# A change to a kernel

A Trainium2 kernel in raw Bass. Each change is traced through the code before it is run; then its result is given, and at the end why.

## The inputs

From the reference program:

~~~python
kernel_name = 'mk_xattn_ffn_d1_seqx_r4_e438a9'
~~~

The reference program's inputs, by name, type and shape:

~~~text
x: float32 [8, 512, 256]
ctx_1024: float32 [8, 512, 256]
L0_xattn_Wq: float32 [256, 256]
L0_xattn_bq: float32 [256]
L0_xattn_Wk: float32 [256, 256]
L0_xattn_bk: float32 [256]
L0_xattn_Wv: float32 [256, 256]
L0_xattn_bv: float32 [256]
L0_xattn_gamma: float32 [256]
L0_xattn_beta: float32 [256]
L0_ffn_gate_w: float32 [8, 256]
L0_ffn_expert_w: float32 [8, 256, 256]
~~~

## The kernel

This version passes the check below. Parts that the changes do not touch are left out, as marked.

~~~python
from contextlib import ExitStack
import concourse.bass as bass
from concourse import mybir
P = 128
F32 = mybir.dt.float32
F32R = mybir.dt.float32r
BF16 = mybir.dt.bfloat16
ALU = mybir.AluOpType
ACT = mybir.ActivationFunctionType
AX_X = mybir.AxisListType.X
H = 16
EPS = 1e-5
Q_BLOCKS = (1, 0, 1, 0, 0, 2)
K_BLOCKS = (0, 1, 1, 0, 2, 0)
Q_STORED = (1, 0, 2)
K_STORED = (2, 0, 1, 0)
Q_PAIRS = (0, 0, 1)
K_PAIRS = (1, 2, 0)
NBLK = len(Q_BLOCKS)
def xattn_ffn_kernel(nc: bass.Bass, x, ctxT, WqT, bq, WkT, bk, WvT, bv, gamma, beta, gateT, expertT, identity_in, out):
    B, S, D = x.shape
    DH = D // H
    TT = S // P
    KC = D // P
    E = gateT.shape[1]
    HG = 4
    NG = H // HG
    GALL = B * NG
    HH = H // KC
    ROWS = NBLK * DH
    SROWS = ROWS + 3
    NT = B * TT
    LOADS = 16
    with ExitStack() as ctx:
        def sb(name, shape, dt=F32):
            return ctx.enter_context(nc.sbuf_tensor(name, shape, dt))
        def sem(name):
            return ctx.enter_context(nc.semaphore(name))
# ... lines 39 to 44 left out
        bias_v = sb("bias_v", [P, D])
# ... lines 46 to 52 left out
        NE = E * D
        v_offset = nc.sbuf_base + (-nc.sbuf_base) % 32
        v_flat = sb("v_all", [P, 2 * KC * NE])
        v_all = v_flat[:, 0:B * TT * D].rearrange("p (b t d) -> p b t d", b=B, t=TT)
# ... lines 57 to 68 left out
        zT = sb("zT", [P, 2, S])
# ... lines 70 to 81 left out
        ps = ctx.enter_context(nc.psum_tensor("ps", [P, 8, 512], F32))
        off = [0]
        def take(n):
            off[0] += n
            return work[:, off[0] - n:off[0]]
        x_in = [take(TT * D).rearrange("p (t d) -> p t d", t=TT) for _ in range(2)]
        ctx_in = [take(KC * S).rearrange("p (c s) -> p c s", c=KC) for _ in range(2)]
        def over_work(name, shape):
            n = shape[0] * shape[1]
            take(n)
            return nc.alloc_sbuf_tensor_at(name, [P] + shape, F32R, offset=work_offset + 4 * (off[0] - n))[:, :, :]
# ... lines 93 to 115 left out
        even = [k_free[:, i * D:(i + 1) * D] for i in (0, 1)]
        odd = [k_free[:, i * D:(i + 1) * D] for i in (2, 3)]
        result = [k_free[:, i * D:(i + 1) * D] for i in (4, 5)]
# ... lines 119 to 125 left out
        op_scr = nc.dram_tensor("op_scr", [B, 2, KC, len(K_STORED) * DH, HH * S], BF16, kind="Internal").ap()
        sh_scr = nc.dram_tensor("sh_scr", [2, 3, P, 32], BF16, kind="Internal").ap()
# ... lines 128 to 137 left out
        bias_v_in = sem("bias_v_in")
# ... lines 139 to 153 left out
        xn_kept = sem("xn_kept")
        xT_ready = sem("xT_ready")
        xnT_high = sem("xnT_high")
        xnT_low = sem("xnT_low")
        k_ready = sem("k_ready")
        v_ready = sem("v_ready")
        q_ready = sem("q_ready")
        hi_done = [sem("hi_q"), sem("hi_k")]
        rest_done = [sem("rest_q"), sem("rest_k")]
        mid_done = [sem("mid_q"), sem("mid_k")]
        lo_done = [sem("lo_q"), sem("lo_k")]
        v_done = sem("v_done")
        op_stored = [[sem(f"{s}_stored{j}") for j in range(2)] for s in "qk"]
        STORES = (len(Q_STORED) * LOADS, len(K_STORED) * LOADS)
        op_loaded = [sem(f"op_loaded{g}") for g in range(NG)]
        OP_LOADS = (len(Q_PAIRS) + len(K_PAIRS)) * LOADS
        scores_ready = sem("scores_ready")
        max_done = sem("max_done")
        maxT_ready = sem("maxT_ready")
        shift_set = sem("shift_set")
        sh_hi = sem("sh_hi")
        sh_rest = sem("sh_rest")
        sh_mid = sem("sh_mid")
        sh_lo = sem("sh_lo")
        sh_stored = sem("sh_stored")
# ... lines 179 to 181 left out
        v_aug_done = sem("v_aug_done")
        pv_done = sem("pv_done")
        zT_done = sem("zT_done")
        zt_done = sem("zt_done")
        recip_done = sem("recip_done")
        z_done = sem("z_done")
# ... lines 188 to 199 left out
        x1_done = sem("x1_done")
        xf_done = sem("xf_done")
        even_set = sem("even_set")
        xfT_ready = sem("xfT_ready")
        xfT_high = sem("xfT_high")
        xfT_whole = sem("xfT_whole")
        xfT_low = sem("xfT_low")
        gate_ready = sem("gate_ready")
        best_done = sem("best_done")
        expert_ready = sem("expert_ready")
        mix_done = sem("mix_done")
        scaled_done = sem("scaled_done")
        sum_done = sem("sum_done")
        out_stored = [sem(f"out_stored{j}") for j in range(2)]
        EARLY = 3
        MIX = E - 2
        block = ctx.enter_context(nc.Block())
        def carry_wait_dve():
            nc.vector.memset(tiny[:, 0:1], 0.0)
        known = lambda v: isinstance(v, int)
        ST_BANKS = (0, 1, 7)
        ST_BATCH = NG * HG * TT
        def st_bank(n):
            return ps[:, ST_BANKS[n % 3], :]
        def st_before(n):
            return n - 2 if n >= 3 else max(m for m in range(-ST_BATCH, 0) if (m + ST_BATCH) % 3 == n % 3) + 1
        def mx_bank(G, n):
            if known(G) and G == 0:
                first = 2 if n == 0 or n % 2 else 0
            else:
                first = 4 - 2 * (n % 2)
            return ps[:, first:first + 2, :]
        ZT_BANK = 6
        def for_batches(eng, body):
            body(0)
            with eng.Fori(1, B - 1) as b:
                body(b)
            body(B - 1)
        @block.sync
        def _(sp):
            def load_x(n, j):
                sp.dma_start(x_in[j], x_b[n]).then_inc(x_loaded[j], LOADS)
            def load_ctx(n, j):
                sp.dma_start(ctx_in[j], ctxT_b[n]).then_inc(ctx_loaded[j], LOADS)
            def over_rows(vector):
                return vector.rearrange("(a d) -> a d", a=1).broadcast_to([P, D])
# ... lines 246 to 250 left out
            sp.dma_start(wv, WvT.rearrange("(c p) o -> p c o", p=P)).then_inc(wv_in, LOADS)
            sp.dma_start(bias_v[:, :], over_rows(bv)).then_inc(bias_v_in, LOADS)
            sp.dma_start(wq, WqT.rearrange("(c p) o -> p c o", p=P)).then_inc(wq_in, LOADS)
            sp.dma_start(bias_q[:, :], bq).then_inc(bias_q_in, LOADS)
# ... lines 255 to 259 left out
            def store_parts(n, j, side):
                sp.wait_ge(lo_done[side], n + 1)
                sp.wait_ge(mid_done[side], n + 1)
                for i, part in reversed(list(enumerate((Q_STORED, K_STORED)[side]))):
                    sp.dma_start(op_scr[n, side, :, DH * i:DH * (i + 1), :].rearrange("m r (h s) -> (r h) m s", s=S),
                                 parts[j][:, side, part, :, :]).then_inc(op_stored[side][j], LOADS)
            def phase1(p):
                for j in range(2):
                    n = 2 * p + j
                    if not (known(n) and n + 2 >= B):
                        sp.wait_ge(ctx_high, n + 1)
                        sp.wait_ge(ctx_low, n + 1)
                        load_ctx(n + 2, j)
                        sp.wait_ge(xn_done, n + 1)
                        load_x(n + 2, j)
                    if not (known(n) and n == 0):
                        store_parts(n - 1, 1 - j, 0)
                    store_parts(n, j, 1)
                    if known(n) and n >= B - 2:
                        load_op(0, n - B + 3)
            def load_op(b, g):
                m, h0 = g * HG // HH, g * HG % HH
                for side, dst, pairs in ((0, q_op, Q_PAIRS), (1, k_op, K_PAIRS)):
                    for i, start in enumerate(pairs):
                        sp.dma_start(dst[2 * DH * i:2 * DH * (i + 1), HG * g:HG * (g + 1), :],
                                     op_scr[b, side, m, DH * start:DH * (start + 2), h0 * S:(h0 + HG) * S].rearrange(
                                         "r (h s) -> r h s", s=S)).then_inc(op_loaded[g], LOADS)
            def load_shift(G, g, store):
                if store:
                    sp.wait_ge(sh_lo, G + 1)
                    sp.wait_ge(sh_hi, G + 1)
                    sp.dma_start(sh_scr[g % 2].rearrange("a p q -> p a q"), shift_parts[:, g % 2, :, :]).then_inc(sh_stored, LOADS)
                    sp.wait_ge(sh_stored, LOADS * (G + 1))
                    for part in range(3):
                        sp.dma_start(q_op[ROWS + part:ROWS + part + 1, HG * g:HG * (g + 1), :].rearrange(
                                         "x h (t a r) -> x (h t) a r", a=4, r=32),
                                     sh_scr[g % 2, part:part + 1].rearrange("x (a c) r -> x c a r", a=4)[:, 0:HG * TT, :, :]
                                     ).then_inc(sh_loaded[g % 2], LOADS)
# ... lines 298 to 309 left out
            def phase2(b):
                if known(b) and b == B - 1:
                    sp.wait_ge(v_aug_done, NG * (B - 1))
                    sp.dma_start(experts, expertT.rearrange("(c p) n -> p c n", p=P)).then_inc(experts_in, LOADS)
                for g in range(NG):
                    G = NG * b + g
                    if not (known(G) and G + 3 >= GALL):
                        if not (known(G) and G == 0):
                            sp.wait_ge(st_ready, HG * TT * G)
                        load_op(b + (g + 3) // NG, (g + 3) % NG)
                    if not (known(G) and G + 1 >= GALL):
                        load_shift(G + 1, (g + 1) % NG, True)
            for_batches(sp, phase2)
            sp.wait_ge(st_ready, HG * TT * (GALL - 2))
            for j in range(2):
                sp.dma_start(x_res[j], x_t[j]).then_inc(x_res_in[j], LOADS)
            for j in range(2):
                sp.wait_ge(x1_done, j + 1)
                sp.dma_start(x_res[j], x_t[2 + j]).then_inc(x_res_in[j], LOADS)
            def phase3(pair, last):
                for j in range(2):
                    T = 2 * pair + j
                    if not last:
                        sp.wait_ge(x1_done, T + 3)
                        sp.dma_start(x_res[j], x_t[T + 4]).then_inc(x_res_in[j], LOADS)
                    sp.wait_ge(sum_done, 3 * (T + 1))
                    sp.dma_start(out_t[T], result[j]).then_inc(out_stored[j], LOADS)
            with sp.Fori(0, NT // 2 - 2) as pair:
                phase3(pair, False)
            phase3(NT // 2 - 2, True)
            phase3(NT // 2 - 1, True)
            for j in range(2):
                sp.wait_ge(out_stored[j], LOADS * (NT // 2))
        @block.gpsimd
        def _(pool):
            nc.gpsimd.memset(eps[:, :], EPS).then_inc(consts_set, 1)
            nc.gpsimd.memset(zeros[:, :], 0.0).then_inc(consts_set, 1)
            nc.gpsimd.memset(row_max[:, :, :], 0.0).then_inc(consts_set, 1)
            nc.gpsimd.memset(v_aug[:, :, :, :, :], 1.0).then_inc(consts_set, 1)
            for e in range(E):
                nc.gpsimd.memset(rank_weight[:, e:e + 1], float(E - e)).then_inc(consts_set, 1)
            pool.wait_ge(consts_set, 4 + E)
            def low_ctx(n, j, p):
                pool.wait_ge(ctx_loaded[j], LOADS * (p + 1))
                pool.wait_ge(ctx_high, n + 1)
                if not (known(n) and n < 2):
                    pool.wait_ge(v_ready, n - 1)
                nc.gpsimd.tensor_tensor(ctx_lo[j], ctx_in[j], ctx_hi[j].bitcast(F32), ALU.subtract).then_inc(ctx_low, 1)
            def low_shift(G, i):
                pool.wait_ge(sh_hi, G + 1)
                pool.wait_ge(shift_set, G + 1)
                nc.gpsimd.tensor_tensor(shift_rest[:, i, :], shift[:, i, :], shift_parts[:, i, 0, :],
                                        ALU.subtract).then_inc(sh_rest, 1)
                pool.wait_ge(sh_rest, G + 1)
                nc.gpsimd.tensor_tensor(shift_parts[:, i, 1, :], shift_rest[:, i, :], zeros[:, :], ALU.add).then_inc(sh_mid, 1)
                pool.wait_ge(sh_mid, G + 1)
                nc.gpsimd.tensor_tensor(shift_parts[:, i, 2, :], shift_rest[:, i, :], shift_parts[:, i, 1, :],
                                        ALU.subtract).then_inc(sh_lo, 1)
            def low_part(n, j, side):
                pool.wait_ge(mid_done[side], n + 1)
                pool.wait_ge(rest_done[side], KC * (n + 1))
                nc.gpsimd.tensor_tensor(parts[j][:, side, 2, :, :], rest[:, side, :, :], parts[j][:, side, 1, :, :],
                                        ALU.subtract).then_inc(lo_done[side], 1)
            pool.wait_ge(consts_set, 4 + E)
            for g in range(NG):
                nc.gpsimd.memset(k_op[ROWS:P, HG * g:HG * (g + 1), :], 1.0).then_inc(ones_set, 1)
            pool.wait_ge(ones_set, NG)
            def phase1(p):
                for j in range(2):
                    n = 2 * p + j
                    if not (known(n) and n + 1 >= B):
                        low_ctx(n + 1, 1 - j, p + j)
                    if not (known(n) and n == 0):
                        low_part(n - 1, 1 - j, 0)
                    low_part(n, j, 1)
            phase1(0)
            with pool.Fori(1, B // 2 - 1) as p:
                phase1(p)
            phase1(B // 2 - 1)
            low_shift(0, 0)
            low_part(B - 1, 1, 0)
            pool.wait_ge(v_done, B)
            pool.wait_ge(xn_kept, B)
            def add_z(G, tile, i):
                pool.wait_ge(recip_done, G + 1)
                nc.gpsimd.tensor_tensor(z_sb[:, i, :, :], zt[:, i, :, 0:DH],
                                        recip[:, i, :].rearrange("p (c a) -> p c a", a=1).broadcast_to([P, DH, DH]),
                                        ALU.mult).then_inc(z_done, 1)
                pool.wait_ge(z_done, G + 1)
                y = normed[:, tile, :].rearrange("p (c d) -> p c d", d=DH)
                nc.gpsimd.tensor_tensor(y, y, z_sb[:, i, :, :], ALU.add).then_inc(y_done, 1)
            def phase2(b):
                for g in range(NG):
                    G = NG * b + g
                    if not (known(G) and G < 2):
                        pool.wait_ge(pv_done, G - 1)
                    nc.gpsimd.tensor_copy(v_aug[:, g % 2, :, :, 0:DH],
                                          v_all[:, b, :, HG * DH * g:HG * DH * (g + 1)].rearrange("p t (h d) -> p t h d", d=DH)
                                          ).then_inc(v_aug_done, 1)
                    if not (known(G) and G + 1 >= GALL):
                        low_shift(G + 1, (g + 1) % 2)
                    if not (known(G) and G < 2):
                        add_z(G - 2, G - 2, g % 2)
            for_batches(pool, phase2)
            def start_sum(T, j):
                pool.wait_ge(xf_done, T + 1)
                if not (known(T) and T < 2):
                    pool.wait_ge(sum_done, 3 * (T - 1))
                nc.gpsimd.tensor_tensor(even[j], x1[j], xf[j], ALU.add).then_inc(even_set, 1)
            def make_x1(T, j, p):
                pool.wait_ge(u_done, T + 1)
                nc.gpsimd.tensor_tensor(u[j], u[j], gamma_bc[:, :], ALU.mult).then_inc(u_gamma, 1)
                pool.wait_ge(u_gamma, T + 1)
                nc.gpsimd.tensor_tensor(u[j], u[j], beta_bc[:, :], ALU.add).then_inc(u_beta, 1)
                pool.wait_ge(u_beta, T + 1)
                pool.wait_ge(x_res_in[j], LOADS * (p + 1))
                if not (known(T) and T < 2):
                    pool.wait_ge(xf_done, T - 1)
                nc.gpsimd.tensor_tensor(x1[j], u[j], x_res[j], ALU.add).then_inc(x1_done, 1)
            def finish_sum(T, j, p):
                pool.wait_ge(mix_done, MIX * (T + 1))
                nc.gpsimd.tensor_tensor(even[j], even[j], odd[j], ALU.add).then_inc(sum_done, 1)
                for e in range(2):
                    pool.wait_ge(scaled_done, 2 * T + e + 1)
                    pool.wait_ge(sum_done, 3 * T + e + 1)
                    if e == 1 and not (known(T) and T < 2):
                        pool.wait_ge(out_stored[j], LOADS * p)
                    nc.gpsimd.tensor_tensor((even, result)[e][j], even[j], scaled[j][:, e, :], ALU.add).then_inc(sum_done, 1)
            make_x1(0, 0, 0)
            make_x1(1, 1, 0)
            add_z(GALL - 2, GALL - 2, 0)
            start_sum(0, 0)
            make_x1(2, 0, 1)
            def phase3(p):
                for j in range(2):
                    T = 2 * p + j
                    if not (known(T) and T + 1 >= NT):
                        start_sum(T + 1, 1 - j)
                    if not (known(T) and T + 3 >= NT):
                        make_x1(T + 3, 1 - j, p + 1 + j)
                    if known(T) and T == 0:
                        add_z(GALL - 1, GALL - 1, 1)
                    finish_sum(T, j, p)
            phase3(0)
            with pool.Fori(1, NT // 2 - 2) as p:
                phase3(p)
            phase3(NT // 2 - 2)
            phase3(NT // 2 - 1)
        @block.scalar
        def _(act):
            act.wait_ge(consts_set, 1)
            def take_std(n, j):
                act.wait_ge(var_done, n + 1)
                nc.scalar.activation(std[:, j, :], mv[:, j, :, 1], ACT.Sqrt, bias=eps[:, 0:1]).then_inc(std_done, 1)
            def high_parts(n, j, p, side, ready, bank, bias):
                act.wait_ge(ready, n + 1)
                if not (known(p) and p == 0):
                    act.wait_ge(op_stored[side][j], STORES[side] * p)
                for m in range(KC):
                    nc.scalar.activation(parts[j][:, side, 0, m, :], ps[:, bank + m, :], ACT.Identity,
                                         bias=bias[:, m:m + 1]).then_inc(hi_done[side], 1)
            def middle_part(n, j, side):
                act.wait_ge(rest_done[side], KC * (n + 1))
                nc.scalar.activation(parts[j][:, side, 1, :, :], rest[:, side, :, :], ACT.Copy).then_inc(mid_done[side], 1)
            def high_shift(G, i):
                act.wait_ge(maxT_ready, G + 1)
                if not (known(G) and G < 2):
                    act.wait_ge(sh_stored, LOADS * (G - 1))
                nc.scalar.activation(shift_parts[:, i, 0, :], maxT[:, i, :], ACT.Copy, scale=-1.0).then_inc(sh_hi, 1)
                nc.scalar.activation(shift[:, i, :], maxT[:, i, :], ACT.Copy, scale=-1.0).then_inc(shift_set, 1)
            def high_ctx(n, j, p):
                act.wait_ge(ctx_loaded[j], LOADS * (p + 1))
                if not (known(n) and n < 2):
                    act.wait_ge(v_ready, n - 1)
                nc.scalar.activation(ctx_hi[j], ctx_in[j], ACT.Copy).then_inc(ctx_high, 1)
            nc.scalar.activation(std[:, 0, 0:1], eps[:, 0:1], ACT.Copy).then_inc(std_done, 1)
            act.wait_ge(wk_in, LOADS)
            nc.scalar.activation(wk_hi, wk, ACT.Copy).then_inc(w_high, 1)
            high_ctx(0, 0, 0)
            take_std(0, 0)
            act.wait_ge(wv_in, LOADS)
            nc.scalar.activation(wv_hi, wv, ACT.Copy).then_inc(w_high, 1)
            act.wait_ge(wq_in, LOADS)
            nc.scalar.activation(wq_hi, wq, ACT.Copy).then_inc(w_high, 1)
            act.wait_ge(bias_k_in, LOADS)
            act.wait_ge(bias_q_in, LOADS)
            def phase1(p):
                for j in range(2):
                    n = 2 * p + j
                    last = known(n) and n == B - 1
                    if not last:
                        high_ctx(n + 1, 1 - j, p + j)
                    high_parts(n, j, p, 1, k_ready, 4, bias_k)
                    act.wait_ge(xT_ready, n + 1)
                    nc.scalar.activation(xnT_hi, ps[:, 0:KC, :], ACT.Copy).then_inc(xnT_high, 1)
                    if not last:
                        take_std(n + 1, 1 - j)
                    if not (known(n) and n == 0):
                        middle_part(n - 1, 1 - j, 0)
                    middle_part(n, j, 1)
                    act.wait_ge(xn_done, n + 1)
                    nc.scalar.activation(normed[:, bass.ds(TT * n, TT), :], xn[j], ACT.Copy).then_inc(xn_kept, 1)
                    high_parts(n, j, p, 0, q_ready, 4 if last else 2, bias_q)
            phase1(0)
            with act.Fori(1, B // 2 - 1) as p:
                phase1(p)
            phase1(B // 2 - 1)
            middle_part(B - 1, 1, 0)
            high_shift(0, 0)
            def e_take_std(r, n=2):
                act.wait_ge(e_var, r + 1)
                if not (known(r) and r == 0):
                    act.wait_ge(e_rstd, r)
                nc.scalar.activation(std[:, 0, 0:n], mv[:, 0, 0:n, 1], ACT.Sqrt, bias=eps[:, 0:1]).then_inc(e_std, 1)
            def take_zT(G, i):
                act.wait_ge(pv_done, G + 1)
                if not (known(G) and G < 2):
                    act.wait_ge(zt_done, 2 * (G - 1))
                elif G == 0:
                    act.wait_ge(xn_kept, B)
                nc.scalar.activation(zT[:, i, :], ps[:, ZT_BANK, :], ACT.Copy).then_inc(zT_done, 1)
            def phase2(b):
                for g in range(NG):
                    G = NG * b + g
                    for h in range(HG):
                        for kt in range(TT):
                            n = HG * TT * G + TT * h + kt
                            act.wait_ge(st_ready, n + 1)
                            if h == 0 and kt == 0 and known(G) and G == 1:
                                for side in range(2):
                                    for j in range(2):
                                        act.wait_ge(op_stored[side][j], STORES[side] * (B // 2))
                            if h == 0 and kt == 0 and not (known(G) and G < 2):
                                act.wait_ge(pv_done, G - 1)
                            nc.scalar.activation(probs[:, g % 2, h, kt, :], st_bank(TT * (HG * g + h) + kt), ACT.Exp).then_inc(exp_done, 1)
                            if h == 1 and kt == 0 and not (known(G) and G + 1 >= GALL):
                                high_shift(G + 1, (g + 1) % 2)
                    if not (known(G) and G < 1):
                        take_zT(G - 1, (g + 1) % 2)
                    if known(G) and G == GALL - 3:
                        e_take_std(0, EARLY)
            for_batches(act, phase2)
            def take_xfT(T, j):
                act.wait_ge(xfT_ready, T + 1)
                if not (known(T) and T < 2):
                    act.wait_ge(expert_ready, (E // 2) * (T - 1))
                nc.scalar.activation(xfT[j], ps[:, 4, 0:D].rearrange("p (c s) -> p c s", c=KC), ACT.Copy).then_inc(xfT_whole, 1)
                act.wait_ge(xfT_whole, T + 1)
                nc.scalar.activation(xfT_hi[:, j, :, :], xfT[j], ACT.Copy).then_inc(xfT_high, 1)
            def scale_last(T, j):
                act.wait_ge(best_done, 4 * (T + 1))
                if not (known(T) and T < 2):
                    act.wait_ge(sum_done, 3 * (T - 1))
                act.wait_ge(expert_ready, (E // 2) * (T + 1))
                for e in range(2):
                    nc.scalar.activation(scaled[j][:, e, :], ps[:, E // 2 - 1, e * D:(e + 1) * D], ACT.Copy,
                                         scale=chosen[j][:, MIX + e:MIX + e + 1]).then_inc(scaled_done, 1)
            e_take_std(1)
            take_xfT(0, 0)
            take_zT(GALL - 1, 1)
            def phase3(p):
                for j in range(2):
                    T = 2 * p + j
                    if not (known(T) and T + 1 >= NT):
                        e_take_std(T + 2)
                        take_xfT(T + 1, 1 - j)
                    scale_last(T, j)
            phase3(0)
            with act.Fori(1, NT // 2 - 1) as p:
                phase3(p)
            phase3(NT // 2 - 1)
        @block.vector
        def _(dve):
            def batch_stats(n, j, p):
                dve.wait_ge(x_loaded[j], LOADS * (p + 1))
                for t in range(TT):
                    nc.vector.bn_stats(bn[:, j, t, :], x_in[j][:, t, :]).then_inc(stats_step, 1)
                dve.wait_ge(stats_step, TT * (n + 1))
                carry_wait_dve()
                for t in range(TT):
                    ins = nc.vector.bn_aggr(mv[:, j, t, :], bn[:, j, t, :])
                ins.then_inc(var_done, 1)
            def norm_batch(n, j):
                dve.wait_ge(std_done, n + 2)
                nc.vector.reciprocal(rstd[:, j, :], std[:, j, :]).then_inc(rstd_done, 1)
                dve.wait_ge(rstd_done, n + 1)
                dve.wait_ge(var_done, n + 1)
                if not (known(n) and n < 2):
                    dve.wait_ge(xT_ready, n - 1)
                    dve.wait_ge(xn_kept, n - 1)
                for t in range(TT):
                    ins = nc.vector.tensor_scalar(xn[j][:, t, :], x_in[j][:, t, :], mv[:, j, t, 0:1], rstd[:, j, t:t + 1],
                                                  ALU.subtract, ALU.mult)
                ins.then_inc(xn_done, 1)
            def take_rest(n, j, side, bank, bias):
                if not (known(n) and n == 0):
                    dve.wait_ge(lo_done[side], n)
                    dve.wait_ge(mid_done[side], n)
                for m in range(KC):
                    dve.wait_ge(hi_done[side], KC * n + m + 1)
                    nc.vector.scalar_tensor_tensor(rest[:, side, m, :], ps[:, bank + m, :], bias[:, m:m + 1],
                                                   parts[j][:, side, 0, m, :], ALU.add, ALU.subtract).then_inc(rest_done[side], 1)
            def row_maxima(G, i, unit):
                dve.wait_ge(scores_ready, 2 * HG * G + unit + 1)
                nc.vector.reduce_max(row_max[:, i, 2 * unit:2 * unit + 2], mx_bank(G, unit), AX_X).then_inc(max_done, 1)
            def transpose_max(G, i):
                dve.wait_ge(max_done, 2 * HG * (G + 1))
                if not (known(G) and G < 2):
                    dve.wait_ge(shift_set, G - 1)
                nc.vector.transpose(maxT[:, i, :], row_max[:, i, :]).then_inc(maxT_ready, 1)
            def low_weight(i, w, w_hi, w_lo):
                dve.wait_ge(w_high, i + 1)
                nc.vector.tensor_tensor(w_lo, w, w_hi.bitcast(F32), ALU.subtract).then_inc(w_low, 1)
# ... lines 623 to 630 left out
            dve.wait_ge(bias_k_in, LOADS)
            dve.wait_ge(bias_v_in, LOADS)
            dve.wait_ge(bias_q_in, LOADS)
            def phase1(p):
                for j in range(2):
                    n = 2 * p + j
                    last = known(n) and n == B - 1
                    def first_max(*units):
                        if last:
                            for unit in units:
                                row_maxima(0, 0, unit)
                    if last:
                        dve.wait_ge(consts_set, 4 + E)
                    else:
                        batch_stats(n + 1, 1 - j, p + j)
                    if not (known(n) and n == 0):
                        take_rest(n - 1, 1 - j, 0, 2, bias_q)
                    first_max(0)
                    take_rest(n, j, 1, 4, bias_k)
                    dve.wait_ge(xT_ready, n + 1)
                    dve.wait_ge(xnT_high, n + 1)
                    nc.vector.tensor_tensor(xnT_lo, ps[:, 0:KC, :], xnT_hi.bitcast(F32), ALU.subtract).then_inc(xnT_low, 1)
                    first_max(1)
                    if not last:
                        norm_batch(n + 1, 1 - j)
                    dve.wait_ge(v_ready, n + 1)
                    for i in range(2):
                        ins = nc.vector.tensor_tensor(v_all[:, n, 2 * i:2 * i + 2, :],
                                                      ps[:, 6 + i, :].rearrange("p (t d) -> p t d", t=2),
                                                      bias_v[:, :].rearrange("p (a d) -> p a d", a=1).broadcast_to([P, 2, D]), ALU.add)
                    ins.then_inc(v_done, 1)
                    first_max(2, 3, 4)
                    if last:
                        take_rest(n, j, 0, 4, bias_q)
                    first_max(*range(5, 2 * HG))
            phase1(0)
            with dve.Fori(1, B // 2 - 1) as p:
                phase1(p)
            phase1(B // 2 - 1)
            transpose_max(0, 0)
            def token_major(G, i, step):
                if step < 2:
                    if step == 0:
                        dve.wait_ge(zT_done, G + 1)
                        if not (known(G) and G < 2):
                            dve.wait_ge(z_done, G - 1)
                    half = slice(step * DH // 2, (step + 1) * DH // 2)
                    nc.vector.transpose(zt[:, i, half, :], zT[:, i, :].rearrange("p (a c) -> p c a", c=DH)[:, half]).then_inc(zt_done, 1)
                else:
                    dve.wait_ge(zt_done, 2 * (G + 1))
                    nc.vector.reciprocal(recip[:, i, :], zt[:, i, :, DH]).then_inc(recip_done, 1)
            def whole_token_major(G, i):
                for step in range(3):
                    token_major(G, i, step)
            for unit in range(2 * HG):
                row_maxima(1, 1, unit)
            source = {0: lambda T, j: normed[:, T, :], 1: lambda T, j: x1[j]}
            def gather_stats(slots, count):
                dve.wait_ge(e_stats, count)
                carry_wait_dve()
                for i in slots:
                    ins = nc.vector.bn_aggr(mv[:, 0, i, :], bn[:, 0, i, :])
                ins.then_inc(e_var, 1)
            def invert_std(r, n):
                dve.wait_ge(e_std, r + 1)
                nc.vector.reciprocal(rstd[:, 0, 0:n], std[:, 0, 0:n]).then_inc(e_rstd, 1)
            def apply_norm(i, T, j, slot):
                if i == 0:
                    if not (known(T) and T < 2):
                        dve.wait_ge(x1_done, T - 1)
                elif not (known(T) and T < 2):
                    dve.wait_ge(even_set, T - 1)
                    dve.wait_ge(xfT_ready, T - 1)
                nc.vector.tensor_scalar((u, xf)[i][j], source[i](T, j), mv[:, 0, slot, 0:1], rstd[:, 0, slot:slot + 1],
                                        ALU.subtract, ALU.mult).then_inc((u_done, xf_done)[i], 1)
            def two_norms(r, a, b, between):
                todo = [(i, t) for i, t in ((0, a), (1, b)) if t is not None]
                dve.wait_ge(x1_done, b[0] + 1)
                for i, t in todo:
                    nc.vector.bn_stats(bn[:, 0, i, :], source[i](*t)).then_inc(e_stats, 1)
                between[0]()
                gather_stats([i for i, _ in todo], NT + r if a is None else 2 * r + 2)
                between[1]()
                invert_std(r, 2)
                dve.wait_ge(e_rstd, r + 1)
                dve.wait_ge(e_var, r + 1)
                for i, t in reversed(todo):
                    apply_norm(i, *t, i)
            def phase2(b):
                for g in range(NG):
                    G = NG * b + g
                    for unit in range(2 * HG):
                        if not (known(G) and G + 2 >= GALL):
                            row_maxima(G + 2, g % 2, unit)
                        if unit == 0 and not (known(G) and G + 1 >= GALL):
                            transpose_max(G + 1, (g + 1) % 2)
                        if 2 <= unit <= 4 and not (known(G) and G < 2):
                            token_major(G - 2, g % 2, unit - 2)
                    if known(G) and G == GALL - 4:
                        dve.wait_ge(y_done, EARLY)
                        for T in range(EARLY):
                            nc.vector.bn_stats(bn[:, 0, T, :], normed[:, T, :]).then_inc(e_stats, 1)
                        gather_stats(range(EARLY), EARLY)
                    if known(G) and G == GALL - 2:
                        dve.wait_ge(experts_in, LOADS)
                        nc.vector.tensor_copy(experts_hi[:, :, :], experts).then_inc(experts_cut, 1)
                        invert_std(0, EARLY)
                        dve.wait_ge(e_rstd, 1)
                        dve.wait_ge(st_ready, HG * TT * (GALL - 2))
                        apply_norm(0, 0, 0, 0)
                        apply_norm(0, 1, 1, 1)
            for_batches(dve, phase2)
            dve.wait_ge(experts_cut, 1)
            dve.wait_ge(v_aug_done, GALL)
            nc.vector.tensor_tensor(experts_lo[:, :, :], experts, experts_hi[:, :, :].bitcast(F32), ALU.subtract).then_inc(experts_ready, 1)
            def choose(T, j, step):
                score = ps[:, 5, 0:E]
                if step == 0:
                    dve.wait_ge(gate_ready, T + 1)
                    nc.vector.reduce_max(best, score, AX_X).then_inc(best_done, 1)
                elif step == 1:
                    dve.wait_ge(best_done, 4 * T + 1)
                    nc.vector.scalar_tensor_tensor(tied, score, best, rank_weight[:, :], ALU.is_equal, ALU.mult).then_inc(best_done, 1)
                elif step == 2:
                    dve.wait_ge(best_done, 4 * T + 2)
                    nc.vector.reduce_max(first, tied, AX_X).then_inc(best_done, 1)
                else:
                    if not (known(T) and T < 2):
                        dve.wait_ge(scaled_done, 2 * (T - 1))
                    dve.wait_ge(best_done, 4 * T + 3)
                    nc.vector.tensor_scalar(chosen[j], rank_weight[:, :], first, None, ALU.is_equal).then_inc(best_done, 1)
            def mix(T, j, e):
                if e == 0:
                    dve.wait_ge(best_done, 4 * T + 4)
                    dve.wait_ge(even_set, T + 1)
                if e % 2 == 0:
                    dve.wait_ge(expert_ready, (E // 2) * T + e // 2 + 1)
                if e >= 2:
                    dve.wait_ge(mix_done, MIX * T + e - 1)
                out_e = ps[:, e // 2, (e % 2) * D:(e % 2 + 1) * D]
                if e == 1:
                    if not (known(T) and T < 2):
                        dve.wait_ge(sum_done, 3 * (T - 1))
                    nc.vector.tensor_scalar(odd[j], out_e, chosen[j][:, e:e + 1], None, ALU.mult).then_inc(mix_done, 1)
                else:
                    total = (even, odd)[e % 2][j]
                    nc.vector.scalar_tensor_tensor(total, out_e, chosen[j][:, e:e + 1], total, ALU.mult, ALU.add).then_inc(mix_done, 1)
            def low_xfT(T, j):
                dve.wait_ge(xfT_high, T + 1)
                if not (known(T) and T < 2):
                    dve.wait_ge(expert_ready, (E // 2) * (T - 1))
                nc.vector.tensor_tensor(xfT_lo[:, j, :, :], xfT[j],
                                        xfT_hi[:, j, :, :].bitcast(F32), ALU.subtract).then_inc(xfT_low, 1)
            apply_norm(0, 2, 0, 2)
            dve.wait_ge(x1_done, 1)
            nc.vector.bn_stats(bn[:, 0, 1, :], x1[0]).then_inc(e_stats, 1)
            gather_stats([1], EARLY + 1)
            whole_token_major(GALL - 2, 0)
            invert_std(1, 2)
            dve.wait_ge(e_rstd, 2)
            dve.wait_ge(e_var, 2)
            apply_norm(1, 0, 0, 1)
            low_xfT(0, 0)
            dve.wait_ge(y_done, GALL - 4)
            def phase3(p):
                for j in range(2):
                    T = 2 * p + j
                    def early():
                        choose(T, j, 0)
                        choose(T, j, 1)
                    def middle():
                        choose(T, j, 2)
                        choose(T, j, 3)
                    def late():
                        mix(T, j, 0)
                        mix(T, j, 1)
                    if known(T) and T + 1 >= NT:
                        early(), middle(), late()
                        for e in range(2, MIX):
                            mix(T, j, e)
                    else:
                        a = None if known(T) and T + 3 >= NT else (T + 3, 1 - j)
                        two_norms(T + 2, a, (T + 1, 1 - j), [early, middle])
                        late()
                        low_xfT(T + 1, 1 - j)
                        mix(T, j, 2)
                        mix(T, j, 3)
                        mix(T, j, 4)
                        mix(T, j, 5)
                    if known(T) and T == 0:
                        whole_token_major(GALL - 1, 1)
            phase3(0)
            dve.wait_ge(y_done, GALL)
            with dve.Fori(1, NT // 2 - 2) as p:
                phase3(p)
            phase3(NT // 2 - 2)
            phase3(NT // 2 - 1)
        @block.tensor
        def _(pe):
            def thirds(dst, pairs):
                for n, (l, r) in enumerate(pairs):
                    ins = nc.tensor.matmul(dst, l, r, start=(n == 0), stop=(n == len(pairs) - 1))
                return ins
            batch_of = {}
            def G_batch(G):
                return G // NG if known(G) else batch_of["b"]
            def G_pair(G):
                return G // 2 + 1 if known(G) else 2 * batch_of["b"] + batch_of["g"] // 2 + 1
            def score_unit(G, g, h, half):
                for qt in (2 * half, 2 * half + 1):
                    score(G, g, h, qt)
            def score(G, g, h, qt):
# ... lines 843 to 859 left out
                if qt % 2:
                    ins.then_inc(scores_ready, 1)
            def phase1(p):
                for j in range(2):
                    n = 2 * p + j
                    first = known(n) and n == 0
                    last = known(n) and n == B - 1
                    def first_max(*units):
                        if last:
                            for unit in units:
                                score_unit(0, 0, unit // 2, unit % 2)
                    if first:
                        pe.wait_ge(w_low, 1)
                        pe.wait_ge(w_high, 1)
                    pe.wait_ge(ctx_high, n + 1)
                    pe.wait_ge(ctx_low, n + 1)
                    if not first:
                        pe.wait_ge(rest_done[1], KC * n)
                    for m in range(KC):
                        cols = slice(m * P, (m + 1) * P)
                        ins = thirds(ps[:, 4 + m, :], [(w[:, c, cols], t[:, c, :]) for c in range(KC) for w, t in (
                            (wk_hi, ctx_hi[j]), (wk_lo, ctx_hi[j]), (wk_hi, ctx_lo[j]))])
                    ins.then_inc(k_ready, 1)
                    first_max(0)
                    if first:
                        pe.wait_ge(identity_loaded, LOADS)
                    pe.wait_ge(xn_done, n + 1)
                    if not first:
                        pe.wait_ge(xnT_low, n)
                    for t in range(TT):
                        for c in range(KC):
                            ins = nc.tensor.transpose(ps[:, c, t * P:(t + 1) * P], xn[j][:, t, c * P:(c + 1) * P], identity[:, :])
                    ins.then_inc(xT_ready, 1)
                    if first:
                        pe.wait_ge(w_low, 2)
                        pe.wait_ge(w_high, 2)
                    else:
                        pe.wait_ge(v_done, n)
                    for t in range(TT):
                        rows = slice(t * P, (t + 1) * P)
                        ins = thirds(ps[:, 6 + t // 2, (t % 2) * D:(t % 2 + 1) * D], [(x[:, c, rows], w[:, c, :]) for c in range(KC) for x, w in (
                            (ctx_hi[j], wv_hi), (ctx_lo[j], wv_hi), (ctx_hi[j], wv_lo))])
                    ins.then_inc(v_ready, 1)
                    first_max(1, 2, 3)
                    if first:
                        pe.wait_ge(w_low, 3)
                        pe.wait_ge(w_high, 3)
                    pe.wait_ge(xnT_high, n + 1)
                    pe.wait_ge(xnT_low, n + 1)
                    if last:
                        pe.wait_ge(rest_done[1], KC * B)
                    elif not first:
                        pe.wait_ge(rest_done[0], KC * n)
                    for m in range(KC):
                        cols = slice(m * P, (m + 1) * P)
                        ins = thirds(ps[:, (4 if last else 2) + m, :], [(w[:, c, cols], t[:, c, :]) for c in range(KC) for w, t in (
                            (wq_hi, xnT_hi), (wq_lo, xnT_hi), (wq_hi, xnT_lo))])
                    ins.then_inc(q_ready, 1)
                    first_max(*range(4, 2 * HG))
            phase1(0)
# ... lines 920 to 922 left out
            pe.wait_ge(rest_done[0], KC * B)
            pe.wait_ge(v_done, B)
            pe.wait_ge(xnT_low, B)
            pe.wait_ge(ones_set, NG)
            def shifted(G, g, h, kt):
                n = TT * (HG * g + h) + kt
                if h == 0 and kt == 0:
                    pe.wait_ge(sh_loaded[g % 2], 3 * LOADS * G_pair(G))
                if not (known(G) and TT * HG * G + TT * h + kt < 3):
                    pe.wait_ge(exp_done, ST_BATCH * G_batch(G) + st_before(n))
                hd = HG * g + h
                nc.tensor.matmul(st_bank(n), k_op[0:SROWS, hd, kt * P:(kt + 1) * P], q_op[0:SROWS, hd, :],
                                 start=True, stop=True).then_inc(st_ready, 1)
            def attend(G, i, kt):
                if kt == 0:
                    pe.wait_ge(v_aug_done, G + 1)
                    if not (known(G) and G == 0):
                        pe.wait_ge(zT_done, G)
                pe.wait_ge(exp_done, HG * TT * G + (HG - 1) * TT + kt + 1)
                for h in range(HG):
# ... lines 943 to 945 left out
                if kt == TT - 1:
                    ins.then_inc(pv_done, 1)
            for h in range(HG):
                for half in range(2):
                    score_unit(1, 1, h, half)
            def phase2(b):
                for g in range(NG):
                    G = NG * b + g
                    def mx(h, half, second):
                        if not (known(G) and G + 2 >= GALL):
                            batch_of["b"] = b + (g + 2) // NG
                            score(G + 2, (g + 2) % NG, h, 2 * half + second)
                    def st(h, kt):
                        batch_of["b"], batch_of["g"] = b, g
                        shifted(G, g, h, kt)
# ... lines 961 to 972 left out
            def transpose_xf(T, j):
                pe.wait_ge(xf_done, T + 1)
                if not (known(T) and T == 0):
                    pe.wait_ge(xfT_whole, T)
                for c in range(KC):
                    ins = nc.tensor.transpose(ps[:, 4, c * P:(c + 1) * P], xf[j][:, c * P:(c + 1) * P], identity[:, :])
                ins.then_inc(xfT_ready, 1)
            def halves(T, j, dst, cols):
                passes = [(l, r, c) for c in range(KC) for l, r in ((xfT_hi, experts_hi), (xfT_lo, experts_hi), (xfT_hi, experts_lo))]
                for n, (l, r, c) in enumerate(passes):
                    ins = nc.tensor.matmul(dst, l[:, j, c, :], r[:, c, cols], start=(n == 0), stop=(n == len(passes) - 1))
                return ins
            def gates(T, j):
                pe.wait_ge(xfT_whole, T + 1)
                if not (known(T) and T == 0):
                    pe.wait_ge(best_done, 4 * T)
                for c in range(KC):
                    ins = nc.tensor.matmul(ps[:, 5, 0:E], xfT[j][:, c, :], gate[:, c, :], start=(c == 0), stop=(c == KC - 1))
                ins.then_inc(gate_ready, 1)
            def expert_pair(T, j, i):
                if i == 0:
                    pe.wait_ge(xfT_high, T + 1)
                    pe.wait_ge(xfT_low, T + 1)
                if not (known(T) and T == 0):
                    if i < MIX // 2:
                        pe.wait_ge(mix_done, MIX * (T - 1) + 2 * i + 2)
                    else:
                        pe.wait_ge(scaled_done, 2 * T)
                halves(T, j, ps[:, i, :], slice(2 * D * i, 2 * D * (i + 1))).then_inc(expert_ready, 1)
            for kt in range(TT):
                if kt == TT - 1:
                    pe.wait_ge(max_done, 2 * HG * GALL)
                    transpose_xf(0, 0)
                attend(GALL - 1, 1, kt)
            pe.wait_ge(exp_done, HG * TT * GALL)
            pe.wait_ge(gate_in, LOADS)
            pe.wait_ge(experts_ready, 1)
            pe.wait_ge(experts_cut, 1)
            gates(0, 0)
            def phase3(p):
                for j in range(2):
                    T = 2 * p + j
                    more = not (known(T) and T + 1 >= NT)
                    for i in range(E // 2):
                        expert_pair(T, j, i)
                        if i == 1 and more:
                            transpose_xf(T + 1, 1 - j)
                    if more:
                        gates(T + 1, 1 - j)
# ... lines 1022 to 1025 left out
def kernel(x, ctx_1024, L0_xattn_Wq, L0_xattn_bq, L0_xattn_Wk, L0_xattn_bk, L0_xattn_Wv, L0_xattn_bv,
# ... lines 1027 to 1030 left out
    D = x.shape[-1]
# ... lines 1032 to 1051 left out
    args = [nc.dram_tensor(f"in_{k}", a.shape, mybir.dt.from_np(a.dtype), kind="ExternalInput").ap() for k, a in arrays.items()]
    out = nc.dram_tensor("out_0", x.shape, F32, kind="ExternalOutput").ap()
# ... lines 1054 to 1057 left out
~~~

## The check

Each version is built for the chip and then run in the instruction-level simulator with its race detector on. The run must end, and the outputs must be finite and agree with the reference within bounds. A version can fail by a data race, a semaphore race, a deadlock, NaN or inf, wrong values, a read of memory that it has not written, or a refusal by the build. The simulator fills memory that was never written with NaN and refuses most reads of bytes that still belong to an earlier tile. The race detector takes semaphore waits and drains, with what follows from them, as order. Queue order serves between TensorE's matmuls and transposes, except in the row-tile case below; on another engine it does not order a compute instruction's write after an earlier compute instruction's read, whatever the distance. It also counts as data races, when nothing orders them, two engines on one PSUM bank and 32-partition quadrant, reads included; two matmuls from different row tiles of one tiling mode into one bank and quadrant; and two Pool instructions in which different Q7 cores both read or both write the same 16 partitions, the cores being counted from each operand's start partition. A wait on an engine's compute instruction covers its earlier compute instructions. Most reads of SBUF or PSUM bytes last written under another tensor's name are refused, padding included.

## Change 1, to the kernel above

~~~diff
--- before.py
+++ after.py
@@ -163,6 +163,7 @@
         mid_done = [sem("mid_q"), sem("mid_k")]
         lo_done = [sem("lo_q"), sem("lo_k")]
         v_done = sem("v_done")
+        last_v_done = sem("last_v_done")
         op_stored = [[sem(f"{s}_stored{j}") for j in range(2)] for s in "qk"]
         STORES = (len(Q_STORED) * LOADS, len(K_STORED) * LOADS)
         op_loaded = [sem(f"op_loaded{g}") for g in range(NG)]
@@ -209,6 +210,7 @@
         expert_ready = sem("expert_ready")
         mix_done = sem("mix_done")
         scaled_done = sem("scaled_done")
+        last_sum_done = sem("last_sum_done")
         sum_done = sem("sum_done")
         out_stored = [sem(f"out_stored{j}") for j in range(2)]
         EARLY = 3
@@ -332,7 +334,10 @@
                     if not last:
                         sp.wait_ge(x1_done, T + 3)
                         sp.dma_start(x_res[j], x_t[T + 4]).then_inc(x_res_in[j], LOADS)
-                    sp.wait_ge(sum_done, 3 * (T + 1))
+                    if known(T) and T == NT - 1:
+                        sp.wait_ge(last_sum_done, 1)
+                    else:
+                        sp.wait_ge(sum_done, 3 * (T + 1))
                     sp.dma_start(out_t[T], result[j]).then_inc(out_stored[j], LOADS)
             with sp.Fori(0, NT // 2 - 2) as pair:
                 phase3(pair, False)
@@ -388,7 +393,11 @@
             phase1(B // 2 - 1)
             low_shift(0, 0)
             low_part(B - 1, 1, 0)
+            pool.wait_ge(bias_v_in, LOADS)
             pool.wait_ge(v_done, B)
+            nc.gpsimd.tensor_tensor(v_all[:, B - 1, :, :], v_all[:, B - 1, :, :],
+                                    bias_v[:, :].rearrange("p (a d) -> p a d", a=1).broadcast_to([P, TT, D]), ALU.add).then_inc(last_v_done, 1)
+            pool.wait_ge(last_v_done, 1)
             pool.wait_ge(xn_kept, B)
             def add_z(G, tile, i):
                 pool.wait_ge(recip_done, G + 1)
@@ -449,7 +458,8 @@
                         make_x1(T + 3, 1 - j, p + 1 + j)
                     if known(T) and T == 0:
                         add_z(GALL - 1, GALL - 1, 1)
-                    finish_sum(T, j, p)
+                    if not (known(T) and T == NT - 1):
+                        finish_sum(T, j, p)
             phase3(0)
             with pool.Fori(1, NT // 2 - 2) as p:
                 phase3(p)
@@ -509,6 +519,9 @@
                     middle_part(n, j, 1)
                     act.wait_ge(xn_done, n + 1)
                     nc.scalar.activation(normed[:, bass.ds(TT * n, TT), :], xn[j], ACT.Copy).then_inc(xn_kept, 1)
+                    if last:
+                        act.wait_ge(v_ready, B)
+                        nc.scalar.activation(v_all[:, n, :, :], ps[:, 6:8, :].rearrange("p b (t d) -> p (b t) d", d=D), ACT.Copy).then_inc(v_done, 1)
                     high_parts(n, j, p, 0, q_ready, 4 if last else 2, bias_q)
             phase1(0)
             with act.Fori(1, B // 2 - 1) as p:
@@ -544,7 +557,7 @@
                             nc.scalar.activation(probs[:, g % 2, h, kt, :], st_bank(TT * (HG * g + h) + kt), ACT.Exp).then_inc(exp_done, 1)
                             if h == 1 and kt == 0 and not (known(G) and G + 1 >= GALL):
                                 high_shift(G + 1, (g + 1) % 2)
-                    if not (known(G) and G < 1):
+                    if not (known(G) and (G < 1 or G >= GALL - 2)):
                         take_zT(G - 1, (g + 1) % 2)
                     if known(G) and G == GALL - 3:
                         e_take_std(0, EARLY)
@@ -573,7 +586,8 @@
                     if not (known(T) and T + 1 >= NT):
                         e_take_std(T + 2)
                         take_xfT(T + 1, 1 - j)
-                    scale_last(T, j)
+                    if not (known(T) and T == NT - 1):
+                        scale_last(T, j)
             phase3(0)
             with act.Fori(1, NT // 2 - 1) as p:
                 phase3(p)
@@ -653,12 +667,13 @@
                     first_max(1)
                     if not last:
                         norm_batch(n + 1, 1 - j)
-                    dve.wait_ge(v_ready, n + 1)
-                    for i in range(2):
-                        ins = nc.vector.tensor_tensor(v_all[:, n, 2 * i:2 * i + 2, :],
-                                                      ps[:, 6 + i, :].rearrange("p (t d) -> p t d", t=2),
-                                                      bias_v[:, :].rearrange("p (a d) -> p a d", a=1).broadcast_to([P, 2, D]), ALU.add)
-                    ins.then_inc(v_done, 1)
+                    if not last:
+                        dve.wait_ge(v_ready, n + 1)
+                        for i in range(2):
+                            ins = nc.vector.tensor_tensor(v_all[:, n, 2 * i:2 * i + 2, :],
+                                                          ps[:, 6 + i, :].rearrange("p (t d) -> p t d", t=2),
+                                                          bias_v[:, :].rearrange("p (a d) -> p a d", a=1).broadcast_to([P, 2, D]), ALU.add)
+                        ins.then_inc(v_done, 1)
                     first_max(2, 3, 4)
                     if last:
                         take_rest(n, j, 0, 4, bias_q)
@@ -679,6 +694,10 @@
                 else:
                     dve.wait_ge(zt_done, 2 * (G + 1))
                     nc.vector.reciprocal(recip[:, i, :], zt[:, i, :, DH]).then_inc(recip_done, 1)
+            def take_zT(G, i):
+                dve.wait_ge(pv_done, G + 1)
+                dve.wait_ge(zt_done, 2 * (G - 1))
+                nc.vector.tensor_copy(zT[:, i, :], ps[:, ZT_BANK, :]).then_inc(zT_done, 1)
             def whole_token_major(G, i):
                 for step in range(3):
                     token_major(G, i, step)
@@ -739,6 +758,7 @@
                         dve.wait_ge(st_ready, HG * TT * (GALL - 2))
                         apply_norm(0, 0, 0, 0)
                         apply_norm(0, 1, 1, 1)
+                        take_zT(G - 1, (g + 1) % 2)
             for_batches(dve, phase2)
             dve.wait_ge(experts_cut, 1)
             dve.wait_ge(v_aug_done, GALL)
@@ -785,6 +805,7 @@
             dve.wait_ge(x1_done, 1)
             nc.vector.bn_stats(bn[:, 0, 1, :], x1[0]).then_inc(e_stats, 1)
             gather_stats([1], EARLY + 1)
+            take_zT(GALL - 2, 0)
             whole_token_major(GALL - 2, 0)
             invert_std(1, 2)
             dve.wait_ge(e_rstd, 2)
@@ -806,8 +827,11 @@
                         mix(T, j, 1)
                     if known(T) and T + 1 >= NT:
                         early(), middle(), late()
-                        for e in range(2, MIX):
+                        for e in range(2, E):
                             mix(T, j, e)
+                        dve.wait_ge(mix_done, MIX * T + E)
+                        dve.wait_ge(out_stored[j], LOADS * (NT // 2 - 1))
+                        nc.vector.tensor_tensor(result[j], even[j], odd[j], ALU.add).then_inc(last_sum_done, 1)
                     else:
                         a = None if known(T) and T + 3 >= NT else (T + 3, 1 - j)
                         two_norms(T + 2, a, (T + 1, 1 - j), [early, middle])
~~~

### Trace

1. The hunks in order.
- New semaphores `last_v_done` and `last_sum_done`.
- SP: the store of tile NT-1 waits `last_sum_done` 1 in place of `sum_done` 3·NT.
- Pool: waits `bias_v_in`, then `v_done` B, adds `bias_v` in place to `v_all[:, B-1]`, and waits `last_v_done`. It skips `finish_sum` for NT-1.
- ACT: copies PSUM banks 6 and 7 to `v_all[:, B-1]` and raises `v_done`. It skips `take_zT` at G = GALL-2 and GALL-1, and `scale_last` at NT-1.
- DVE: drops the last V evacuation and gains `take_zT` for GALL-3 and GALL-2. For tile NT-1 it mixes all E experts and writes `result[1]`.

2. Shapes and legality. `ps[:, 6:8, :]` has two banks of 512. With D = 256 the rearrange gives [P, 4, 256] in uniform steps, equal to `v_all[:, n]`, n being the integer B-1. `for t in range(TT)` into `ps[:, 6 + t // 2, ...]` puts t = 0,1 in bank 6 and t = 2,3 in bank 7, so (b t) is t. ACT reads PSUM and writes SBUF. Pool touches only `v_all` and `bias_v`, both SBUF, as the skill's PSUM page requires of it. The value is still the sum plus the bias, in fp32.

3. Can `v_done` be met by the wrong increment? DVE gives B-1 increments, ACT one. PE's last V waits `v_done` n = B-1. ACT increments only after `act.wait_ge(v_ready, B)`, which PE raises after that wait. So ACT's increment cannot stand in for a DVE one. The final waits for B on PE and Pool need all of them. Ordered.

4. Who else is on banks 6 and 7 then? The last `first_max` scores have `mx_bank(0, n)` starting at 2 or 0, and the last Q uses 4 and 5. ST bank 7 and ZT bank 6 come after `pe.wait_ge(v_done, B)`. No conflict with ACT's read.

5. Does the ACT wait for `v_ready` B hang? PE's V needs batch B-2's `v_done` and batch B-1's `xn_done`. Nothing there needs `hi_q` of the last batch. DVE's removed wait was `v_ready`; its next works, `row_maxima` and `take_rest`, wait on `scores_ready` and `hi_done`. No cycle in the printed lines. The head of `score` is left out, but an increment it might want from `v_done` depends on no later score.

6. Pool's add. Is `bias_v` in place? `pool.wait_ge(bias_v_in, LOADS)`. Are the raw values written? `v_done` B. Does `v_aug` read the finished sum? `pool.wait_ge(last_v_done, 1)` precedes it, which also answers the GPSIMD page's warning that consecutive Pool instructions are no barrier. Later tenants of the last batch's bytes, if `experts_lo` is one, wait `v_aug_done` GALL, which covers the add. All operands start at partition 0.

7. Did Pool or PE lean on DVE's progress through `v_done` B? PE also waits `rest_done[0]` and `xnT_low` B by name. Pool next writes `v_aug`, which it set itself, and `z_sb` after `recip_done`. No loss visible.

8. Zt handover. ACT now takes G = 0 to GALL-4, then GALL-1. DVE takes GALL-3 (g = 2, slot 1, odd, agrees) and GALL-2 (slot 0). Total increments stay GALL.
DVE's take of GALL-3 waits `pv_done` GALL-2; PE's `attend(GALL-3)` had waited `zT_done` GALL-3, all from ACT. DVE's take of GALL-2 waits `pv_done` GALL-1, behind `zT_done` GALL-2. ACT's last waits `pv_done` GALL, behind GALL-1; also behind `xfT_ready` 1, which needs `xf_done` 1, issued after DVE's own wait for GALL-1. Every increment is ordered with every wait.

9. WAR on `zT`. Slot 1's earlier reader is the transpose of GALL-5; `zt_done` 2·(GALL-4) covers it. Slot 0: GALL-4, covered by 2·(GALL-3). ACT's final write to slot 1 waits 2·(GALL-2), the transposes of GALL-3. `token_major` waits `zT_done` G+1, so the DVE read after the DVE write has its semaphore.

10. Deadlock at G = GALL-2? DVE has already done `transpose_max(GALL-1)` at unit 0. `attend(GALL-3)` needs exps, `v_aug_done` GALL-2 and ACT's take of GALL-4, none behind DVE's new wait. ACT's `high_shift(GALL-1)` finds `maxT_ready` GALL. After the loop, `take_zT(GALL-2, 0)` needs `attend(GALL-2)`, whose needs are `v_aug_done` GALL-1, `zT_done` GALL-2 (given) and exps. The place of `attend` inside PE's `phase2` is left out, but `attend(GALL-1, 1, kt)` alone is after it. `e_take_std(1)` needs `e_var` 2, issued before the new take. No cycle.

11. Order lost because `zT_done` GALL-1 no longer comes from ACT after its last exps. Does DVE's `xf[0]` write rely on it? `invert_std(1, 2)` waits `e_std` 2, which ACT issues after `phase2`, so the exps are covered. PE waits `exp_done` in full before the experts. DVE reads bank 6 while ACT reads 0, 1 and 7: different banks.

12. Tile NT-1, with MIX 6, taking E = 8 (`ps[:, E // 2 - 1]` is bank 3). e = 6 waits `expert_ready` 4T+4 and `mix_done` 6T+5, covering e = 4 into `even`. e = 7 waits 6T+6, covering e = 5 into `odd`. The final add waits 6T+8; six per earlier tile plus eight meets it exactly. Bank 3 was read by ACT for NT-2; PE's `scaled_done` 2T covers that before rewriting.
Bytes: `even[1]` starts from `start_sum(NT-1)`, still issued at NT-2, and `even_set` T+1 is waited. `result[1]` was last stored for NT-3; `out_stored[1]` reaches LOADS·(NT/2-1) exactly then, and the next store waits `last_sum_done`.

13. Leftover waits on skipped increments. `scaled_done`: PE's highest is 2(NT-1), DVE's 2(NT-2), both supplied. `sum_done`: SP's highest is now 3(NT-1), supplied by tiles 0 to NT-2. `mix_done` beyond 6·NT meets no wait but DVE's own. SP ends on `out_stored` NT/2 each, still reached. Only the order of fp32 additions changes.

14. Weighing. The riskiest new access is DVE's write of `zT` with its shared `zT_done`, closed by `dve.wait_ge(pv_done, G + 1)` and `dve.wait_ge(zt_done, 2 * (G - 1))`. The two-engine `v_done` is closed by `act.wait_ge(v_ready, B)`. Hidden overlays leave some doubt. The forecast is a pass.

Verdict before the run: it passes the check (chance of passing: 88 in 100).

### Result

The version passed the check.

## Why change 1 passed

A near version failed with a semaphore race:

~~~text
SemaphoreRace: DVE (I-3219) increments semaphore 193:sum_done from 93 to 94 and is not ordered after Pool (I-1125)'s wait for it >= 91, which can be met by Pool (I-1122) (incremented it to 91) and also by this update: on hardware the wait may pass after either.
~~~

From that version to this one:

~~~diff
--- before.py
+++ after.py
@@ -211,4 +211,5 @@
         mix_done = sem("mix_done")
         scaled_done = sem("scaled_done")
+        last_sum_done = sem("last_sum_done")
         sum_done = sem("sum_done")
         out_stored = [sem(f"out_stored{j}") for j in range(2)]
@@ -334,5 +335,8 @@
                         sp.wait_ge(x1_done, T + 3)
                         sp.dma_start(x_res[j], x_t[T + 4]).then_inc(x_res_in[j], LOADS)
-                    sp.wait_ge(sum_done, 3 * T + 1 if known(T) and T == NT - 1 else 3 * (T + 1))
+                    if known(T) and T == NT - 1:
+                        sp.wait_ge(last_sum_done, 1)
+                    else:
+                        sp.wait_ge(sum_done, 3 * (T + 1))
                     sp.dma_start(out_t[T], result[j]).then_inc(out_stored[j], LOADS)
             with sp.Fori(0, NT // 2 - 2) as pair:
@@ -828,5 +832,5 @@
                         dve.wait_ge(mix_done, MIX * T + E)
                         dve.wait_ge(out_stored[j], LOADS * (NT // 2 - 1))
-                        nc.vector.tensor_tensor(result[j], even[j], odd[j], ALU.add).then_inc(sum_done, 1)
+                        nc.vector.tensor_tensor(result[j], even[j], odd[j], ALU.add).then_inc(last_sum_done, 1)
                     else:
                         a = None if known(T) and T + 3 >= NT else (T + 3, 1 - j)
~~~

The easiest place to break is the last tile's sum, which moves from Pool to DVE. NT is 32, so T is NT-1 = 31. At T = 30 Pool's `finish_sum` raises `sum_done` to 91, 92 and 93, and itself waits for 91 and 92 between its adds.

DVE's final add waits for its own `mix_done` and for `out_stored[j]` at `LOADS * (NT // 2 - 1)`, which is 15 stores and so covers tile 29 only. Its latest `sum_done` wait, in `mix` at e == 1, is `3 * (T - 1)` = 90. None of these puts the add after Pool's waits for tile 30, or after the increments to 91 and 92 that those waits count.

In the near version that add incremented `sum_done`. The message names this: DVE's step from 93 to 94 is not ordered after Pool's wait for 91, which either update can meet, so on hardware that wait may pass on DVE's update.

Here the add does `.then_inc(last_sum_done, 1)`, and SP waits `sp.wait_ge(last_sum_done, 1)` for the last store. One increment and one wait use that semaphore, and `sum_done` again has Pool alone as its writer. The rule comes from the message and the check's text. The data of DVE's final add were already guarded by `mix_done` and `out_stored`, and those waits are the same in both versions. Harm on a chip from the near version: not run.

The trace in hindsight. The forecast was right. Step 12 decides the data side: `mix_done` 6T+8 = 194 and 15 stores of `result[1]`, both correct on recount. Step 13 counts that SP's highest `sum_done` wait is 93 and is supplied, but never asks why DVE has its own semaphore. Step 14 names the shared `zT_done` and `v_done` as the risks and misses the `sum_done` race that `last_sum_done` prevents. Steps 5 and 10 rest partly on the left-out head of `score` and the body of `phase2`. The pass settles in the simulator the doubts about a deadlock there and about hidden overlays.

To carry over. When the last trip of a counted step moves to another engine, check for every earlier wait on the shared semaphore, including the old engine's waits on its own counts, that its increment is ordered after the wait or after the increments that the wait counts; if not, a separate semaphore removes the ambiguity.
